# A change to a kernel

A Trainium2 kernel in Tile. Each change is traced through the code before it is run; then its result is given, and at the end why.

## The kernel

This version passes the check below. Parts that the changes do not touch are left out, as marked.

~~~python
import heapq
import itertools
import math
from collections import defaultdict, deque
from contextlib import ExitStack
import numpy as np
import concourse.bass as bass
import concourse.tile as tile
from concourse import mybir
from concourse.masks import make_identity
from concourse._compat import with_exitstack
F = mybir.dt.float32
I32 = mybir.dt.int32
AF = mybir.ActivationFunctionType
ALU = mybir.AluOpType
AX = mybir.AxisListType
PSUM = bass.MemoryType.PSUM
DRAM = bass.MemoryType.DRAM
P = 128
S = 256
D = 256
H = 16
DH = 16
FF = 1024
NE = 8
HID = 64
# ... lines 27 to 30 left out
PE, DVE, ACT, POOL, SP = "PE", "DVE", "ACT", "POOL", "SP"
DMA = "DMA"
DVE2 = "DVE2"
# ... lines 34 to 40 left out
BF = mybir.dt.bfloat16
# ... lines 42 to 67 left out
        self.engine = None
# ... lines 69 to 138 left out
        start, engine, length = best(p, choices)
# ... lines 140 to 146 left out
        p.engine = uses[0]
        if engine in SETTING:
# ... lines 149 to 181 left out
def network(ctx: ExitStack, tc: tile.TileContext, a: dict, out: bass.AP):
    nc = tc.nc
    T = out.shape[0]
    B = T // S
    NT = T // P
    CAP = -(-T // 4)
    NSL = NE * CAP
    CBLK = min(512, CAP)
    QT_ = CBLK // P
    cst = ctx.enter_context(tc.tile_pool(name="cst", bufs=1))
    dpool = ctx.enter_context(tc.tile_pool(name="dpool", bufs=1, space=DRAM))
    h2buf = dpool.tile([T, D], F, name="h2buf")
# ... lines 194 to 200 left out
    ident = cst.tile([P, P], F, name="ident")
    make_identity(nc, ident)
    ones = cst.tile([P, P], F, name="ones")
    nc.gpsimd.memset(ones, 1.0)
    negh = cst.tile([P, 1], F, name="negh")
    nc.gpsimd.memset(negh, -0.5)
    cols = cst.tile([P, N_COLS], F, name="cols")
    nc.sync.dma_start(cols, a["cols"])
    condT = cst.tile([P, B], F, name="condT")
    nc.sync.dma_start(condT, a["condT"])
    L_all = cst.tile([P, NT, NE], F, name="L_all")
    styc = cst.tile([P, 2, B], F, name="styc")
    demc = cst.tile([P, B, 2], F, name="demc")
# ... lines 214 to 221 left out
    def load_w(pool, name, n, rows=D, tag=None):
        k = rows // P
# ... lines 224 to 235 left out
    def normalize(o, x2, mv, rstd):
        for t in range(2):
            nc.vector.tensor_scalar(
                o[:, t, :], x2[:, t, :], mv[:, t, 0:1], rstd[:, t : t + 1], ALU.subtract, ALU.mult
# ... lines 240 to 254 left out
    def project(ps, xT, w, n0=0):
        for t in range(2):
            for c in range(2):
                nc.tensor.matmul(
                    ps[:, t, :], xT[:, c, t * P : (t + 1) * P], w[:, c, n0 : n0 + D],
# ... lines 260 to 266 left out
    def get(r, name, shape=None, dtype=F):
        pool, own, turns = rings[r]
        yield turns
        return pool.tile(shape or own, dtype, name=name, tag=r)
    def back(r):
        return "back", rings[r][2]
# ... lines 273 to 275 left out
        ps = yield from get("mm", "mm", TS)
# ... lines 277 to 308 left out
    def condition_tables(l, w, style, demod, d2, n, at=0.0):
        yield None, at
# ... lines 311 to 319 left out
        w2 = yield from get("sh", "w2")
        s2 = sm.tile([P, 2, B], F, name="s2", bufs=2)
        ps = yield from get("mm", "mm", [P, 2, B])
# ... lines 323 to 333 left out
        nc.vector.tensor_mul(w2, w, w)
        nc.vector.tensor_mul(s2, style, style)
        ps = yield from get("mm", "mm", [P, 2, B])
        yield PE, 1.8
        for m in range(2):
            for c in range(2):
                nc.tensor.matmul(
                    ps[:, m, :], w2[:, c, m * P : (m + 1) * P], s2[:, c, :], start=(c == 0), stop=(c == 1)
# ... lines 342 to 350 left out
    def demodulation(demod, d2, b0, b1, after=None, at=0.0):
        if after is not None:
            yield "join", after
            yield None, at
# ... lines 355 to 377 left out
    W3 = [P, NT, NE]
    SLAB = P // NE
    NSB = -(-NT // SLAB)
    AT1 = 8
    i8b = cst.tile([P, P, 2], BF, name="i8b")
    prow = cst.tile([P, 1], F, name="prow")
    none = cst.tile([P, 1], F, name="none")
    place = cst.tile([P, CAP // P], F, name="place")
    ttb = cst.tile([P, NT], BF, name="ttb")
    rev = cst.tile([P, NE], F, name="rev")
    utb = cst.tile([P, P], BF, name="utb")
    e8b = cst.tile([P, NE], BF, name="e8b")
    oneb = cst.tile([P, 1], BF, name="oneb")
    before = cst.tile([P, NSB, NT * NE], BF, name="before")
    def numbers():
        yield None, 300.0
        io = yield from get("sh", "io", [P, P, 2], I32)
# ... lines 395 to 399 left out
        nc.vector.tensor_scalar(rev, io[:, :NE, 0], -1.0, float(NE), ALU.mult, ALU.add)
        yield back("sh")
        io = yield from get("sh", "io", [P, 2, P], I32)
        yield POOL, 0.3
        nc.gpsimd.iota(io[:, 0, :NT], [[1, NT]], base=0, channel_multiplier=0)
        nc.gpsimd.iota(io[:, 1, :1], [[1, 1]], base=0, channel_multiplier=1)
        yield ACT, 0.5
        nc.scalar.copy(ttb, io[:, 0, :NT])
        nc.scalar.copy(prow, io[:, 1, :1])
        nc.scalar.activation(none, io[:, 1, :1], AF.Copy, bias=float(T))
        yield POOL, 1.0
        nc.gpsimd.memset(oneb, 1.0)
        nc.gpsimd.affine_select(
            utb, oneb.to_broadcast([P, P]), [[1, P]], ALU.is_ge, 0.0, base=0, channel_multiplier=-1
        )
        nc.gpsimd.iota(io[:, 0, :NE], [[-1, NE]], base=P, channel_multiplier=1)
        yield DVE, 0.4
        nc.vector.tensor_single_scalar(io[:, 0, :NE], io[:, 0, :NE], NE - 1, ALU.bitwise_and)
        nc.vector.tensor_scalar(e8b, io[:, 0, :NE], 0.0, None, ALU.is_equal)
        nc.gpsimd.iota(io[:, 1, : CAP // P], [[P, CAP // P]], base=0, channel_multiplier=1)
        yield ACT, 0.3
        nc.scalar.copy(place, io[:, 1, : CAP // P])
        yield back("sh")
        for n in range(NSB):
            yield POOL, 1.2
            nc.gpsimd.affine_select(
                before[:, n, :], e8b.unsqueeze(1).to_broadcast(W3),
                [[NE, NT], [1, NE]], ALU.is_gt, 0.0, base=-P * n, channel_multiplier=-1,
            )
    NHI = NSL // P
    LATE = 2 * min(4, B)
    firsts = cst.tile([P, 2, NT], F, name="firsts")
    nths = cst.tile([P, 2, NT], F, name="nths")
# ... lines 433 to 439 stand in the diff
        revb = rev.unsqueeze(1).to_broadcast(shape)
        lg = L_all[:, a:b, :]
        mk = [mbs[:, k, a * NE : b * NE].rearrange("p (t e) -> p t e", e=NE) for k in range(2)]
        for k in range(2):
            e3 = yield from get("sh", "e3", shape)
            if k == 1:
                l2 = yield from get("sh", "lg", shape)
                yield DVE2, 0.1 + W * 0.0095
# ... lines 448 to 450 left out
            def each(v):
                return v.unsqueeze(2).to_broadcast(shape)
            for n in range(5):
                yield DVE2 if n in (1, 2, 4) else DVE, 0.1 + W * 0.0095
                if n == 0:
                    nc.vector.tensor_reduce(top, lg, AX.X, ALU.max)
                elif n == 1:
                    nc.vector.tensor_tensor(e3, lg, each(top), ALU.is_equal)
                elif n == 2:
                    nc.vector.tensor_tensor(e3, e3, revb, ALU.mult)
                elif n == 3:
                    nc.vector.tensor_reduce(first, e3, AX.X, ALU.max)
                else:
                    nc.vector.tensor_tensor(mk[k], each(first), revb, ALU.is_equal)
            yield back("sh")
        yield back("sh")
    def places_of(a, b):
# ... lines 468 to 473 stand in the diff
            for n in range(n0, n1):
                nc.tensor.matmul(
                    cps[: wide[n], k, n : n + 1], mbs[:, k, n * P : n * P + wide[n]], oneb, start=True, stop=True
                )
        for n in range(n0, n1):
            yield DVE, 0.15
            nc.vector.tensor_copy(cntb[: wide[n], :, n], cps[: wide[n], :, n])
        yield back("mm")
        step = 2 if 2 * W * NE <= 512 else 1
# ... lines 483 to 495 stand in the diff
            nc.vector.tensor_tensor(e3, loc, mbs[:, k0 : k0 + step, a * NE : b * NE], ALU.mult)
            yield back("mm")
            yield DVE, 0.1 + step * W * 0.0095
            nc.vector.tensor_reduce(
                nths[:, k0 : k0 + step, a:b], e3.rearrange("p k (t e) -> p k t e", e=NE), AX.X, ALU.add
            )
            yield back("sh")
    def tokens_of(a, b, wide, into):
        W = b - a
        shape = [P, 2, 2, W]
        f = yield from get("sh", "hf", shape)
        i = yield from get("sh", "hi", shape, I32)
        hl = yield from get("sh", "hl", shape, BF)
# ... lines 509 to 515 stand in the diff
        nc.vector.tensor_single_scalar(i[:, 1], i[:, 0], P - 1, ALU.bitwise_and)
        nc.vector.tensor_single_scalar(i[:, 0], i[:, 0], 7, ALU.logical_shift_right)
# ... lines 518 to 532 stand in the diff
        def by_place(ol, oh, o1, k, t, w, before):
            yield ACT, 0.15 + 0.125 * w
            nc.scalar.activation(oh[:, :, 1, :, :], o1, AF.Copy, scale=prow)
            yield back("sh")
            if before is not None:
                yield "join", before
            yield from product(ol, oh, k, t, w)
        for k in range(2):
            for t in range(0, W, AT1):
                w = min(AT1, W - t)
                ol = yield from get("sh", "ol", [P, w // 2, P, 2], BF)
                o1 = yield from get("sh", "o1", [P, w // 2, NHI, 2], BF)
                oh = yield from get(wide, "oh", [P, w // 2, 2, NHI, 2], BF)
                def each(v, n):
                    return v.rearrange("p (g i) -> p g i", i=2).unsqueeze(2).to_broadcast([P, w // 2, n, 2])
                numbers_ = i8b.unsqueeze(1).to_broadcast([P, w // 2, P, 2])
                yield DVE2, 0.08 + 0.067 * w
                nc.vector.tensor_tensor(o1, numbers_[:, :, :NHI, :], each(hl[:, 0, k, t : t + w], NHI), ALU.is_equal)
                yield DVE2, 0.08 + 0.067 * w
                nc.vector.tensor_tensor(ol, numbers_, each(hl[:, 1, k, t : t + w], P), ALU.is_equal)
                yield DVE2, 0.08 + 0.067 * w
                nc.vector.tensor_tensor(oh[:, :, 0, :, :], o1, each(ttb[:, a + t : a + t + w], NHI), ALU.mult)
                last = Part(by_place(ol, oh, o1, k, t, w, last))
                yield last
        yield back("sh")
        yield "join", last
    def routed_early(sequences):
        for p in sequences[: B - LATE // 2]:
            yield "join", p
        for step in (choices_of, places_of):
# ... lines 563 to 570 stand in the diff
    def rowA(name):
        o, n = ROWS_A[name]
        return rowsA[:, o : o + n]
    def weight(name, n, k=2, p=P):
        return wA.tile([p, k, n], F, name="w_" + name)
    wqkv = {l: weight(f"wqkv{l}", 3 * D) for l in (1, 2)}
    wout = {l: weight(f"wo{l}", D) for l in (1, 2)}
    wg1, wdn, wr = weight("wg1", P), weight("wdn", HID), weight("wr", NE)
    wg2 = wA.tile([P, D], F, name="wg2")
# ... lines 580 to 586 left out
    def constants():
# ... lines 588 to 594 left out
        ps = yield from get("mm", "mm", [P, D])
# ... lines 596 to 606 left out
        nc.gpsimd.affine_select(hsel, ones[:, :8], [[-DH, 8]], ALU.is_ge, 0.0, base=0, channel_multiplier=1)
        nc.gpsimd.affine_select(hsel, hsel, [[DH, 8]], ALU.is_ge, 0.0, base=DH - 1, channel_multiplier=-1)
        yield DVE, 0.2
        nc.vector.tensor_reduce(evens, hsel.rearrange("p (i e) -> p e i", e=2), AX.X, ALU.add)
# ... lines 611 to 614 left out
    sums = {}
# ... lines 616 to 630 left out
    sm = pa.enter_context(tc.tile_pool(name="sm", bufs=8))
    vaug_turn = {1: Turns(1), 2: Turns(1)}
    answered = [Turns(0) for _ in range(B)]
    def windows(kk, j0, n):
        v = kk[:, :, j0 * DH : j0 * DH + D]
        return bass.AP(v.tensor, v.offset, [v.ap[0], v.ap[1], (DH, n), (1, D)])
    def head_softmax_attention(kk, o0, b, exact):
# ... lines 638 to 642 left out
        def weights(t, j0, n, t1=None):
            ts = slice(t, t + 1 if t1 is None else t1)
# ... lines 645 to 649 left out
            return bass.AP(v.tensor, v.offset + 9 * 0 + 8 + 8 * (j0 - 8), [v.ap[0], v.ap[1], (8, n), (9, H)])
        for j0 in range(0, 9, 4):
# ... lines 652 to 655 left out
            yield DVE2, 0.57 * n if w == D else 0.4
            nc.vector.tensor_tensor(
                pr, kk[:, :, :w].unsqueeze(2).to_broadcast([P, 2, n, w]), windows(kk, j0, n)[:, :, :, :w], ALU.mult
            )
            for t in range(2):
                yield DVE, 0.3 * n if w == D else 0.26
                nc.vector.tensor_reduce(
                    e[:, t, j0 : j0 + n, :] if exact
                    else e[:, t, 8 : 8 + w // DH, j0 : j0 + n].rearrange("p h j -> p j h"),
                    pr[:, t].rearrange("p j (h d) -> p j h d", d=DH), AX.X, ALU.add,
# ... lines 666 to 672 left out
        if exact:
# ... lines 674 to 677 left out
            nc.vector.tensor_reduce(mx, e.rearrange("p t j h -> p t h j"), AX.X, ALU.max)
            nc.vector.tensor_tensor(e, e, mx.unsqueeze(2).to_broadcast([P, 2, H, H]), ALU.subtract)
# ... lines 680 to 692 left out
        if exact:
            yield DVE, 1.5
            nc.vector.tensor_reduce(rs, e.rearrange("p t j h -> p t h j"), AX.X, ALU.add)
        else:
            rs2 = sm.tile([P, 2, H], F, name="rs2", bufs=3)
            yield DVE, 1.5
            nc.vector.tensor_reduce(rs, e[:, :, 8:, :8], AX.X, ALU.add)
            nc.vector.tensor_reduce(rs2, weights(0, 8, 8, 2).rearrange("p t j h -> p t h j"), AX.X, ALU.add)
# ... lines 701 to 703 left out
        def summed(t, one, two):
# ... lines 705 to 710 left out
            for n in (4, 2):
                yield DVE2, 0.1 + 0.27 * n
                nc.vector.tensor_tensor(one[:, :n], one[:, :n], one[:, n : 2 * n], ALU.add)
            yield DVE2, 0.8
            nc.vector.tensor_tensor(o0[:, t, :], one[:, 0], one[:, 1], ALU.add)
            o = o0[:, t, :].rearrange("p (h d) -> p h d", h=H)
            nc.vector.tensor_tensor(o, o, rs[:, t].unsqueeze(2).to_broadcast([P, H, DH]), ALU.mult)
            yield back("hp")
        if b < 2:
            acc = yield from get("mm", "mm", [P, 2, D])
            for t in range(2):
                for j0 in (0, 8):
                    pr = yield from get("hp", "hprod2")
                    yield DVE2, 2.3
                    nc.vector.tensor_tensor(
                        pr.rearrange("p j (h d) -> p j h d", d=DH),
                        weights(t, j0, 8)[:, 0].unsqueeze(3).to_broadcast([P, 8, H, DH]),
# ... lines 728 to 737 left out
                nc.vector.tensor_tensor(
                    o0[:, t, :].rearrange("p (h d) -> p h d", h=H), acc[:, t, :].rearrange("p (h d) -> p h d", h=H),
                    rs[:, t].unsqueeze(2).to_broadcast([P, H, DH]), ALU.mult,
# ... lines 741 to 744 left out
        for t in range(2):
            prs = []
            for j0 in (8, 0):
                pr = yield from get("hp", "hprod2")
                prs.append(pr)
                yield DVE2, 2.3
                nc.vector.tensor_tensor(
                    pr.rearrange("p j (h d) -> p j h d", d=DH),
                    weights(t, j0, 8)[:, 0].unsqueeze(3).to_broadcast([P, 8, H, DH]),
# ... lines 754 to 761 left out
    def cosine_queries_and_keys(hT, qT, kT):
        bqk = rowA("bqk1").rearrange("p (h d) -> p h d", d=DH)
        def normed(qk, n2):
# ... lines 765 to 767 left out
            yield DVE2, 0.7
            nc.vector.tensor_tensor(qk, qk, n2.unsqueeze(2).to_broadcast([P, 2 * H, DH]), ALU.mult)
        yield "stage", "queries by token"
        halves = []
        for t in range(2):
# ... lines 773 to 788 left out
            nc.vector.tensor_reduce(n2, sq, AX.X, ALU.add)
# ... lines 790 to 816 left out
        ps = yield from get("mm", "mm", TS)
# ... lines 818 to 827 left out
        ps = yield from get("mm", "mm", TS)
# ... lines 829 to 871 left out
        ps = yield from get("mm", "mm", TS)
# ... lines 873 to 877 left out
    def attention(l, hT, b, exact, beside=None):
# ... lines 879 to 893 left out
        if exact and l == 2:
            both = yield from get("hp", "both")
# ... lines 896 to 982 left out
        ps = yield from get("mm", "mm", TS)
# ... lines 984 to 1004 left out
    def adapter_weights(b, wd, wu):
        yield "stage", "adapter's weights"
        yield "join", adapter_part
        g1 = yield from get("sh", "dgbb", [P, 2 * HID])
        g2 = yield from get("sh", "ugbb", [P, 2 * D])
# ... lines 1010 to 1038 left out
    def add_bo2(c2):
        yield "stage", "bias"
        yield POOL, 1.3
        nc.gpsimd.tensor_tensor(c2, c2, rowA("bo2").unsqueeze(1).to_broadcast([P, 2, D]), ALU.add)
# ... lines 1043 to 1045 left out
    def sequence(b, exact):
# ... lines 1047 to 1058 left out
        ps = yield from get("mm", "mm", TS)
# ... lines 1060 to 1068 left out
        ps = yield from get("mm", "mm", [P, 2, D])
# ... lines 1070 to 1073 left out
        nc.scalar.copy(
            kk.rearrange("p t (r d) -> p t r d", r=2), ps.unsqueeze(2).to_broadcast([P, 2, 2, D])
# ... lines 1076 to 1085 left out
        ps = yield from get("mm", "mm", TS)
# ... lines 1087 to 1119 left out
        ps = yield from get("mm", "mm", [P, 2, D])
# ... lines 1121 to 1132 left out
        ps = yield from get("mm", "mm", TS)
# ... lines 1134 to 1146 left out
        ps = []
# ... lines 1148 to 1151 left out
        for t in range(2):
            r = slice(t * HID, (t + 1) * HID)
# ... lines 1154 to 1172 left out
        ps = yield from get("mm", "mm", [P, 2, D])
# ... lines 1174 to 1187 left out
        nc.sync.dma_start(h2buf[b * S : (b + 1) * S, :].rearrange("(t p) d -> p t d", p=P), xh)
        hT = yield from transposed(xh, "hT", scale=lambda c: col("ln2g", c), bias=lambda c: col("ln2b", c))
        yield back("sh")
        ps = yield from get("mm", "mm", [P, 2, NE])
# ... lines 1192 to 1213 left out
    again = wA.tile([1, 1], I32, name="again")
    def smallest(g, r):
# ... lines 1216 to 1219 left out
        nc.vector.tensor_scalar(okay, r, 1e-20, None, ALU.is_ge)
        yield DVE2, 0.5
        nc.vector.scalar_tensor_tensor(okay, r, 1e20, okay, ALU.is_le, ALU.mult)
        yield DVE, 0.4
        nc.vector.tensor_reduce(okmin[:, g : g + 1], okay, AX.XYZ, ALU.min)
        yield back("sh")
        yield back("sums")
    def moderate():
# ... lines 1228 to 1239 left out
        ps = yield from get("mm", "mm", [P, B // NR])
# ... lines 1241 to 1243 left out
        nc.vector.tensor_reduce(oksum, ps[0:1, :], AX.X, ALU.add)
# ... lines 1245 to 1259 left out
    wD = pb.enter_context(tc.tile_pool(name="wD", bufs=1))
# ... lines 1261 to 1265 left out
    sm = pb.enter_context(tc.tile_pool(name="smD", bufs=8))
    g12 = wD.tile([P, 2, NT], F, name="g12")
    gslot = wD.tile([P, NHI], F, name="gslot")
    grow = wD.tile([P, NHI], I32, name="grow")
    row = wD.tile([P, NHI], I32, name="row")
    tok = wD.tile([P, NHI], I32, name="tok")
    w_eff = wD.tile([P, 2, FF], F, name="w_eff")
    w_con = wD.tile([P, 8, D], F, name="w_con")
    b_eff = wD.tile([P, 8], F, name="b_eff")
    rowsD = wD.tile([P, N_ROWS_D], F, name="rowsD")
# ... lines 1276 to 1278 left out
    qacc = wD.tile([P, 2, 2 * 4 + 3], F, name="qacc")
    aphr = wD.tile([P, D], F, name="aphr")
    waq = {n: wD.tile([P, 2, D], F, name="wa_" + n) for n in ("aq", "ak")}
    abq = {n: wD.tile([P, 2], F, name="ab_" + n) for n in ("aq", "ak")}
    wphi, aphi = waq["aq"], abq["aq"]
    phs = wD.tile([P, 1], F, name="phs")
    bvec = wD.tile([P, 2, B], F, name="bvec")
    wcat = wD.tile([P, 8, D], F, name="wcat")
    bcon = wD.tile([P, D], F, name="bcon")
    ids = wD.tile([P, 3, NT], I32, name="ids")
    keep = 1.0 - 0.2
    def bc(v):
        return v.unsqueeze(2).to_broadcast(W3)
    def column(name, dtype=F):
        return wD.tile([P, NT], dtype, name=name)
    def column_h(name, dtype=F):
        return wD.tile([P, NHI], dtype, name=name)
# ... lines 1296 to 1302 stand in the diff
        counted = Part(ends())
# ... lines 1304 to 1348 stand in the diff
        nc.vector.tensor_copy(ti, to[:, 0])
        nc.vector.scalar_tensor_tensor(tq, to[:, 0], float(P), to[:, 1], ALU.mult, ALU.add)
        nc.vector.tensor_single_scalar(ti, ti, 1, ALU.bitwise_and)
        yield DVE, 1.0
        nc.vector.scalar_tensor_tensor(grow, late, float(T), tq, ALU.mult, ALU.add)
        nc.vector.tensor_copy(rf, ti)
        nc.vector.scalar_tensor_tensor(rf, rf, 1.0 - P, to[:, 1], ALU.mult, ALU.add)
        nc.vector.tensor_add(rf, rf, tq)
        nc.vector.scalar_tensor_tensor(rf, rf, none, used, ALU.subtract, ALU.mult)
        nc.vector.tensor_scalar(row, rf, none, None, ALU.add)
    def gates():
# ... lines 1360 to 1365 stand in the diff
        nc.scalar.activation(pr, pr, AF.Exp)
        yield DVE, 1.2
        nc.vector.tensor_reduce(sm_, pr, AX.X, ALU.add)
        nc.vector.reciprocal(sm_, sm_)
        yield DVE2, 0.7
        nc.vector.tensor_tensor(pr, pr, bc(sm_), ALU.mult)
# ... lines 1372 to 1385 stand in the diff
            yield DVE, 1.2
            nc.vector.tensor_reduce(g, e3, AX.X, ALU.add)
            nc.vector.scalar_tensor_tensor(g, s_, float(CAP), g, ALU.is_le, ALU.mult)
            gk.append(g)
        yield DVE, 1.4
        nc.vector.tensor_add(den, gk[0], gk[1])
        nc.vector.tensor_scalar_max(den, den, float(np.finfo(np.float32).eps))
        nc.vector.reciprocal(den, den)
        for k in range(2):
# ... lines 1395 to 1397 left out
        ps = yield from get("mm", "mm", [P, P])
        yield PE, 0.2
        nc.tensor.transpose(ps[: 2 * NT, :], g12.rearrange("p k t -> p (k t)"), ident)
        gT = yield from get("sh", "g12T", [P, P])
        yield DVE, 0.3
        nc.vector.tensor_copy(gT[: 2 * NT, :], ps[: 2 * NT, :])
        yield back("mm")
        yield SP, 0.1
        nc.sync.dma_start(gbuf.rearrange("(r p) o -> r (p o)", p=P), gT[: 2 * NT, :])
        yield back("sh")
    lanes_w, lanes_b = Turns(2), Turns(4)
    hid_turn = Turns(2)
# ... lines 1410 to 1415 stand in the diff
        yield POOL, 1.1 * QT_
        for j in range(j0, j0 + QT_):
            nc.gpsimd.indirect_dma_start(
                gslot[:, j : j + 1], None, gbuf[:, :], bass.IndirectOffsetOnAxis(ap=grow[:, j : j + 1], axis=0)
            )
        yield None, 2.0
    def add_to_tokens(y, j0, n):
        for t in range(n):
            yield scatter_turn
            yield POOL, 1.6
            nc.gpsimd.indirect_dma_start(
                rrows[:, :], bass.IndirectOffsetOnAxis(ap=row[:, j0 + t : j0 + t + 1], axis=0), y[:, t, :], None,
# ... lines 1428 to 1433 left out
    def behind_gathers(t):
        yield "join", gathered
        yield POOL, 0.15
        nc.gpsimd.memset(t, 0.0)
    def load_expert(e, w):
        yield lanes_w
        w["w1"] = yield from get("big", "w1", [P, 2, FF])
        w["w2"] = yield from get("big", "w2", [P, 8, D])
        w["b2"] = yield from get("sh", "b2", [P, D])
        if e == 1:
# ... lines 1444 to 1449 stand in the diff
        nc.sync.dma_start(w["b2"], a["b2"][e : e + 1, :].to_broadcast([P, D]))
        yield DMA, 10.5
# ... lines 1452 to 1458 stand in the diff
            x = yield from get("sh", "xg")
            xg += [x[:, 0, :], x[:, 1, :]]
        yield POOL, 1.1 * QT_
# ... lines 1462 to 1468 stand in the diff
        yield DMA, 2.6
        yield None, 2.0
        if e == 0 and blk > 0:
            yield "join", turned_first
        hT = []
        for c in range(2):
            ps = yield from get("mm", "mm", [P, QT_, P])
            yield PE, 0.55
            for t in range(QT_):
                nc.tensor.transpose(ps[:, t, :], xg[t][:, c * P : (c + 1) * P], ident)
            h = yield from get("sh", "ehT", [P, CBLK])
# ... lines 1480 to 1485 left out
        if e == 0 and blk == 0:
# ... lines 1487 to 1493 left out
        last = e == NE - 1 and blk == CAP // CBLK - 1 and QT_ % 2 == 0
        wide = QT_ // 2 if last else QT_
        hid = []
        def relu(f, ps, c0):
            bcol = cols[:, C_B1 + 8 * e + f : C_B1 + 8 * e + f + 1]
            o = hid[f // 4][:, f % 4, c0 : c0 + wide * P]
            engine = yield (ACT, 0.1 + 0.15 * wide), (DVE, 0.1 + 0.16 * wide)
# ... lines 1501 to 1505 left out
        for q0 in range(0, QT_, wide):
            c0 = q0 * P
            rs = []
            for f in range(8):
                if q0 == 0 and f % 4 == 0:
                    h = yield from get("big", "hid", [P, 4, CBLK])
                    hid.append(h)
                ps = yield from get("mm", "bh", [P, wide * P])
                yield PE, 0.465 * wide
                for c in range(2):
                    nc.tensor.matmul(
                        ps, w["w1"][:, c, f * P : (f + 1) * P], hT[c][:, c0 : c0 + wide * P], start=(c == 0), stop=(c == 1)
# ... lines 1518 to 1520 left out
            if q0 + wide == QT_:
# ... lines 1522 to 1526 left out
            for t0 in range(q0, q0 + wide, each):
                n = min(each, QT_ - t0)
                ps = yield from get("mm", "by", [P, 2, D])
                for t in range(n):
                    yield PE, 3.72
                    for f in range(8):
                        nc.tensor.matmul(
                            ps[:, t, :], hid[f // 4][:, f % 4, (t0 + t) * P : (t0 + t + 1) * P], w["w2"][:, f, :],
# ... lines 1535 to 1538 left out
                nc.vector.tensor_add(ysb[:, :n, :], ps[:, :n, :], w["b2"].unsqueeze(1).to_broadcast([P, n, D]))
# ... lines 1540 to 1553 left out
        if blk == CAP // CBLK - 1:
# ... lines 1555 to 1559 left out
    def butterfly_stage(x, w, s, transposed):
# ... lines 1561 to 1569 left out
        for o, i, y in ((u, w5[..., 0, 0], t[0]), (v, w5[..., 0, 1], t[1]), (u, w5[..., 1, 0], t[2])):
            yield DVE2, 1.1
            nc.vector.tensor_tensor(y, o, i, ALU.mult)
        yield DVE2, 0.7
        nc.vector.tensor_tensor(u, t[0], t[1], ALU.add)
        yield DVE2, 1.1
        nc.vector.tensor_tensor(v, v, w5[..., 1, 1], ALU.mult)
        yield DVE2, 0.7
# ... lines 1578 to 1580 left out
    def butterflies(after):
# ... lines 1582 to 1584 left out
        yield from behind_gathers(w_eff[:, 0, 0:1])
# ... lines 1586 to 1600 left out
        ps = yield from get("mm", "mm", [P, 8])
# ... lines 1602 to 1624 left out
        for p in first_parts[: NG + 2]:
# ... lines 1626 to 1638 left out
    cw = wD.tile([P, 2, D], F, name="cw")
    wq = {n: wD.tile([P, 2, D], F, name="wq_" + n) for n in ("aq", "ak")}
    wav = wD.tile([P, 2, D], F, name="wav")
    wD_iw2 = wD.tile([P, 2, D], F, name="w_iw2")
    def last_weights():
        yield from behind_gathers(cw[:, 0, 0:1])
# ... lines 1645 to 1650 left out
    NG = B - direct
    gram = []
    grams = itertools.count()
    def answer(b):
        for p in blocks:
# ... lines 1656 to 1670 left out
        ps = yield from get("mm", "mm", TS)
# ... lines 1672 to 1701 left out
        else:
            for q, n in enumerate(("aq", "ak")):
# ... lines 1704 to 1717 left out
    def squares():
        for p in first_parts[:NG]:
            yield "join", p
        g0 = yield from get("big", "g0", [P, D + 1])
        g1 = yield from get("big", "g1", [P, P + 1])
# ... lines 1723 to 1759 left out
    def phi_weights():
        blk = yield from get("sh", "blk", [P, 2, P])
# ... lines 1762 to 1810 left out
        ps = yield from get("mm", "mm", TS)
# ... lines 1812 to 1819 left out
        ps = yield from get("mm", "mm", TS)
# ... lines 1821 to 1836 left out
        ps = yield from get("mm", "mm", TS)
# ... lines 1838 to 1886 left out
        nc.vector.tensor_reduce(smax, awr, AX.X, ALU.max, negate=True)
# ... lines 1888 to 1896 left out
        for g, k0 in enumerate((0, 2, 10)):
# ... lines 1898 to 1906 left out
        ps = yield from get("mm", "mm", TS)
# ... lines 1908 to 1923 left out
    def norms(before):
# ... lines 1925 to 1929 left out
        ps = yield from get("mm", "mm", TS)
        yield PE, 0.3
        nc.tensor.matmul(ps[:, 0, 0:2], ones, qs, start=True, stop=True)
        tot = wD.tile([P, 2], F, name="tot")
        rn = wD.tile([P, 2], F, name="rn")
# ... lines 1935 to 1945 left out
    def norm_rows():
        yield "join", norm_part
# ... lines 1948 to 1950 left out
        ps = yield from get("mm", "mm", TS)
# ... lines 1952 to 1966 left out
    def tables(b, gt):
        for n, q in (("pw", 0), ("ct", 1), ("ms", 2)):
            for t in range(2):
                j = 2 * b + t
                yield POOL, 1.1
                nc.gpsimd.indirect_dma_start(
                    gt[n][:, t, :], None, a[n + "gb"][:, :],
                    bass.IndirectOffsetOnAxis(ap=ids[:, q, j : j + 1], axis=0),
# ... lines 1975 to 1982 left out
    def modulated(engine, name, xh, gt, n, i, cost, o=None):
# ... lines 1984 to 1991 left out
    def side_part(xh, gt, n, i, name, into, engine=POOL):
# ... lines 1993 to 1999 left out
    def answer_out(b, begin, before):
# ... lines 2001 to 2003 left out
        if b < 2:
            yield from table_tiles(b, gt)
            yield "join", first_parts[-3]
# ... lines 2007 to 2014 left out
        yield None, 9.0 if b in (2, 3) else 2.0
        ps = yield from get("mm", "mm", [P, 2, D])
# ... lines 2017 to 2020 left out
        nc.vector.tensor_add(v, ps, rowD("bv").unsqueeze(1).to_broadcast([P, 2, D]))
        yield back("mm")
        for p in before:
            yield "join", p
        ph = yield from get("sh", "ph")
        ps = yield from get("mm", "mm", [P, 2, D])
# ... lines 2027 to 2029 left out
        yield "join", rows_part
        yield DVE, 0.7
        nc.vector.tensor_add(ph, ps, aphr.unsqueeze(1).to_broadcast([P, 2, D]))
# ... lines 2033 to 2035 left out
        s_ = sm.tile([P, 2, H], F, name="s_")
        rs = sm.tile([P, 2, H], F, name="rs_")
        yield DVE, 1.1
        nc.vector.tensor_reduce(
            s_.rearrange("p t h -> p (t h)"), ph.rearrange("p t (h m) -> p (t h) m", m=DH), AX.X, ALU.add
        )
        nc.vector.tensor_scalar_mul(s_, s_, phs)
        nc.vector.reciprocal(rs, s_)
# ... lines 2044 to 2046 left out
        for f in (s_, rs):
            yield DVE, 0.7
            nc.vector.tensor_tensor(vh, vh, f.rearrange("p t h -> p (t h)").unsqueeze(2).to_broadcast(SB), ALU.mult)
# ... lines 2050 to 2061 left out
        late = b < 3
        pt = Part(side_part(xh, gt, "ct", 2, "t", cT, DVE if late else POOL))
        ps_ = Part(side_part(xh, gt, "ms", 0, "s", cT, DVE if late else POOL))
        if not late:
# ... lines 2066 to 2068 left out
        if late:
# ... lines 2070 to 2074 left out
        ps = yield from get("mm", "mm", TS)
# ... lines 2076 to 2078 left out
        engine = yield (DVE, 0.7), (ACT, 0.6)
# ... lines 2080 to 2090 left out
        ps = yield from get("mm", "mm", TS)
        for m in range(2):
            yield PE, 3.5
            for i, (n, k0) in enumerate((("x", 6), ("t", 2), ("s", 4), ("h", 0))):
                for c in range(2):
                    nc.tensor.matmul(
                        ps[:, m, :], wcat[:, k0 + c, m * P : (m + 1) * P], cT[n][:, c, :],
# ... lines 2098 to 2106 left out
        ps = yield from get("mm", "mm", [P, 2, D])
# ... lines 2108 to 2112 left out
        nc.vector.tensor_add(u, ps, rowD("intb2").unsqueeze(1).to_broadcast([P, 2, D]))
# ... lines 2114 to 2116 left out
        ps = yield from get("mm", "mm", TS)
# ... lines 2118 to 2121 left out
        engine = yield (DVE, 0.9), (ACT, 1.0)
# ... lines 2123 to 2133 left out
        yield "join", matrices
# ... lines 2135 to 2155 left out
        nc.gpsimd.tensor_tensor(x3, x3, bcon.unsqueeze(1).to_broadcast([P, 2, D]), ALU.add)
        for p in gs:
            yield "join", p
        ps = yield from get("mm", "do", [P, 2, D])
# ... lines 2160 to 2175 left out
    routed = Part(routing())
    loads, blocks = [], []
    for e in range(NE):
        w = {}
        loads.append(Part(load_expert(e, w)))
        for blk in range(CAP // CBLK):
            blocks.append(Part(expert_block(e, blk, w, loads[-1], routed)))
    lanes_c, lanes_d = Turns(6), Turns(4)
    weights_part = Part(last_weights())
    matrices = Part(butterflies([]))
    table_part = Part(small_tables())
    first_parts = [Part(answer(b)) for b in range(B)]
    square_part = Part(squares() if NG > 0 else iter(()))
    norm_part = Part(norms([*first_parts, square_part, table_part]))
    rows_part = Part(norm_rows())
# ... lines 2191 to 2197 stand in the diff
    pb.close()
def _layout(i):
    x = np.asarray(i["x"])
    B = x.shape[0]
    T = B * S
    g = {k: np.asarray(v) for k, v in i.items()}
    cc = np.ascontiguousarray
    a = {}
    a["x"] = cc(x.reshape(T, D))
# ... lines 2207 to 2211 left out
    a["ids"] = cc(np.stack(ids, axis=1))
# ... lines 2213 to 2230 left out
    cols.append(g["L0_ffn_b1"].reshape(8 * NE, P).T)
# ... lines 2232 to 2235 left out
    one = np.zeros((2, *bq2.shape), np.float32)
# ... lines 2237 to 2240 left out
    a["cols"] = cc(np.concatenate(cols, axis=1))
# ... lines 2242 to 2256 left out
    a["wqkv1"] = cc(
        np.concatenate([placed(g["L0_attn_Wq"].T), placed(g["L0_attn_Wk"].T), g["L0_attn_Wv"].T], axis=1)
    )
    a["wqkv2"] = cc(np.concatenate([placed(g["L0_ffn_wq"]), placed(g["L0_ffn_wk"]), g["L0_ffn_wv"]], axis=1))
# ... lines 2261 to 2263 left out
    a["wg2"] = cc(np.repeat(g["L0_attn_Wg2"].T, DH, axis=1)[:, turned])
    a["wdn"] = cc(g["L0_cond2_down_project"])
    a["wup"] = cc(g["L0_cond2_up_project"])
    a["dgb"] = cc(np.concatenate([g["L0_cond2_down_gamma"], g["L0_cond2_down_beta"]], axis=1))
    a["ugb"] = cc(np.concatenate([g["L0_cond2_up_gamma"], g["L0_cond2_up_beta"]], axis=1))
    a["wr"] = cc(g["L0_ffn_wr"])
    a["w1"] = cc(g["L0_ffn_w1"])
    a["w2"] = cc(g["L0_ffn_w2"])
# ... lines 2272 to 2277 left out
    blk = np.zeros((D, P), np.float32)
    for h in range(H):
        blk[h * DH : (h + 1) * DH, (h % 8) * DH : (h % 8 + 1) * DH] = g["L1_attn_weights"][h].T
    a["ablk"] = blk
    a["pwgb"] = cc(np.concatenate([g["L1_cond2_pw_g"], g["L1_cond2_pw_b"]], axis=1))
    a["ctgb"] = cc(
        np.concatenate([g["L1_cond2_cp_g"], g["L1_cond2_cp_b"], g["L1_cond2_tm_g"], g["L1_cond2_tm_b"]], axis=1)
    )
    a["msgb"] = cc(np.concatenate([g["L1_cond2_ms_g"], g["L1_cond2_ms_b"]], axis=1))
# ... lines 2287 to 2297 left out
def kernel(**inputs):
# ... lines 2299 to 2306 left out
    B = given["condT"].shape[1]
# ... lines 2308 to 2312 left out
~~~

## The check

Each version is built for the chip and then run in the instruction-level simulator with its race detector on. The run must end, and the outputs must be finite and agree with the reference within bounds. A version can fail by a data race, a semaphore race, a deadlock, NaN or inf, wrong values, a read of memory that it has not written, or a refusal by the build. The simulator fills memory that was never written with NaN and refuses most reads of bytes that still belong to an earlier tile. Tile gives a tile its slot at its first write; tiles of one tag take their slots in the order in which the code first writes them, while other ready work may be reordered; a deadlock over slots is found when the kernel is built.

## Change 1, to the kernel above

~~~diff
--- before.py
+++ after.py
@@ -433,7 +433,8 @@
     tops = cst.tile([P, 2, NT], F, name="tops")
     mbs = cst.tile([P, 2, NT * NE], BF, name="mbs")
     cntb = cst.tile([P, 2, NSB], BF, name="cntb")
-    early = cst.tile([P, 2, 2 * NHI], F, name="early")
+    early = cst.tile([P, 2, NHI], F, name="early")
+    etok = cst.tile([P, NHI], I32, name="etok")
     def choices_of(a, b):
         W = b - a
         shape = [P, W, NE]
@@ -468,6 +469,7 @@
         W = b - a
         n0, n1 = a // SLAB, -(-b // SLAB)
         wide = [(min(b, (n + 1) * SLAB) - n * SLAB) * NE for n in range(n1)]
+        rows = [slice(max(0, a - n * SLAB) * NE, wide[n]) for n in range(n1)]
         cps = yield from get("mm", "cnt", [P, 2, NSB])
         yield PE, 0.07 * 2 * (n1 - n0)
         for k in range(2):
@@ -483,13 +485,20 @@
         for k0 in range(0, 2, step):
             shape = [P, step, W * NE]
             loc = yield from get("mm", "loc", shape)
-            yield PE, (1 + n1) * step * (0.05 + W * 0.0065)
+            yield PE, (1 + n1 - n0) * step * 1.5 * (0.05 + W * 0.0065)
             for i in range(step):
                 nc.tensor.matmul(loc[:, i, :], utb, mbs[:, k0 + i, a * NE : b * NE], start=True, stop=False)
-                for n in range(n1):
+                for n in range(n0, n1):
+                    r = rows[n]
+                    w = r.stop - r.start
+                    if k0 + i == 1:
+                        nc.tensor.matmul(
+                            loc[:, i, :].rearrange("p (t e) -> p t e", e=NE), cntb[r, 0, n : n + 1].to_broadcast([w, P]),
+                            e8b[r].unsqueeze(1).to_broadcast([w, W, NE]), start=False, stop=False,
+                        )
                     nc.tensor.matmul(
-                        loc[:, i, :], cntb[: wide[n], k0 + i, n : n + 1].to_broadcast([wide[n], P]),
-                        before[: wide[n], n, a * NE : b * NE], start=False, stop=(n == n1 - 1),
+                        loc[:, i, :], cntb[r, k0 + i, n : n + 1].to_broadcast([w, P]),
+                        before[r, n, a * NE : b * NE], start=False, stop=(n == n1 - 1),
                     )
             e3 = yield from get("sh", "e3", shape)
             yield DVE, 0.1 + step * W * 0.0095
@@ -509,7 +518,8 @@
         nth = nths[:, :, a:b]
         yield DVE, 1.3
         nc.vector.tensor_scalar(f[:, 0], nth, float(CAP), float(2 * NSL), ALU.is_gt, ALU.mult)
-        for k, (op, at) in enumerate(((ALU.add, NE * CAP - 1), (ALU.subtract, (NE + 1) * CAP))):
+        op, at = (ALU.add, NE * CAP - 1) if a == 0 else (ALU.subtract, (NE + 1) * CAP)
+        for k in range(2):
             nc.vector.scalar_tensor_tensor(f[:, 1, k], firsts[:, k, a:b], -float(CAP), nth[:, k], ALU.mult, op)
             nc.vector.scalar_tensor_tensor(i[:, 0, k], f[:, 1, k], float(at), f[:, 0, k], ALU.add, ALU.add)
         yield DVE, 0.8
@@ -518,15 +528,16 @@
         nc.vector.tensor_copy(hl, i)
         yield back("sh")
         yield back("sh")
-        tps = yield from get("mm", "tps", [P, 2, 2 * NHI])
+        tps = yield from get("mm", "tps", [P, 2, NHI])
         into.append(tps)
         last = None
         def product(ol, oh, k, t, w):
             yield PE, 0.135 * w
             for i in range(w):
                 nc.tensor.matmul(
-                    tps[:, k, :], ol[:, i // 2, :, i % 2], oh[:, i // 2, :, :, i % 2].rearrange("p a h -> p (a h)"),
-                    start=(t + i == 0), stop=(t + i == W - 1),
+                    tps.rearrange("p a h -> p (a h)"), ol[:, i // 2, :, i % 2],
+                    oh[:, i // 2, :, :, i % 2].rearrange("p a h -> p (a h)"),
+                    start=(k == 0 and t + i == 0), stop=(k == 1 and t + i == W - 1),
                 )
             yield back("sh")
             yield back(wide)
@@ -563,8 +574,9 @@
             yield from step(0, NT - LATE)
         got = []
         yield from tokens_of(0, NT - LATE, "kk", got)
-        yield DVE, 0.8
+        yield DVE, 0.6
         nc.vector.tensor_copy(early, got[0])
+        nc.vector.scalar_tensor_tensor(etok, early[:, 0], float(P), early[:, 1], ALU.mult, ALU.add)
         yield back("mm")
     rowsA = wA.tile([P, N_ROWS_A], F, name="rowsA")
     nc.scalar.dma_start(rowsA, a["rows_a"].to_broadcast([P, N_ROWS_A]))
@@ -1296,7 +1308,8 @@
     rest = []
     late = column_h("late")
     used = column_h("used")
-    cc = wD.tile([P, 2, NE], F, name="cc")
+    of_early, of_late = column_h("of_early"), column_h("of_late")
+    cc = wD.tile([P, 2, 2, NE], F, name="cc")
     def routing():
         yield from choices_of(NT - LATE, NT)
         yield from places_of(NT - LATE, NT)
@@ -1304,45 +1317,68 @@
         yield counted
         got = []
         yield from tokens_of(NT - LATE, NT, "big", got)
-        both = yield from get("sh", "both", [P, 2, 2, NHI])
         to = wD.tile([P, 2, NHI], F, name="to")
         yield "join", counted
-        yield DVE, 0.75
-        nc.vector.tensor_add(both.rearrange("p k a h -> p k (a h)"), got[0], early)
+        yield DVE, 0.4
+        nc.vector.tensor_tensor(to, got[0], of_late.unsqueeze(1).to_broadcast([P, 2, NHI]), ALU.mult)
         yield back("mm")
         yield DVE2, 1.0
-        nc.vector.tensor_tensor(to, both[:, 1], late.unsqueeze(1).to_broadcast([P, 2, NHI]), ALU.mult)
-        nc.vector.tensor_add(to, to, both[:, 0])
+        nc.vector.tensor_tensor(early, early, of_early.unsqueeze(1).to_broadcast([P, 2, NHI]), ALU.mult)
+        nc.vector.tensor_add(to, to, early)
         yield DVE, 0.3
         nc.vector.scalar_tensor_tensor(tok, to[:, 0], float(P), to[:, 1], ALU.mult, ALU.add)
-        yield back("sh")
         rest.append(Part(gates()))
         yield rest[-1]
         rest.append(Part(slots(to)))
         yield rest[-1]
     def ends():
-        ps = yield from get("mm", "mm", [P, 2, NE])
-        yield PE, 0.5
-        for k in range(2):
-            for n in range(NSB):
-                w = min(SLAB, NT - n * SLAB) * NE
-                nc.tensor.matmul(
-                    ps[:, k, :], cntb[:w, k, n : n + 1].to_broadcast([w, P]), e8b[:w],
-                    start=(n == 0), stop=(n == NSB - 1),
-                )
+        ps = yield from get("mm", "mm", [P, 2, 2, NE])
+        yield PE, 0.6
+        border = NT - LATE
+        for c, (a, b) in enumerate(((0, border), (border, NT))):
+            n0, n1 = a // SLAB, -(-b // SLAB)
+            for k in range(2):
+                for n in range(n0, n1):
+                    r = slice(max(0, a - n * SLAB) * NE, (min(b, (n + 1) * SLAB) - n * SLAB) * NE)
+                    nc.tensor.matmul(
+                        ps[:, c, k, :], cntb[r, k, n : n + 1].to_broadcast([r.stop - r.start, P]), e8b[r],
+                        start=(n == n0), stop=(n == n1 - 1),
+                    )
         yield DVE, 0.15
         nc.vector.tensor_copy(cc, ps)
         yield back("mm")
-        from_ = wD.tile([P, NE], F, name="from_")
+        all_ = wD.tile([P, 2, NE], F, name="all_")
+        ends_ = wD.tile([P, 4, NE], F, name="ends_")
+        first_end, early_end, late_start, second_end = (ends_[:, i] for i in range(4))
+        room = wD.tile([P, NE], F, name="room")
+        kept = wD.tile([P, 2, NE], F, name="kept")
         E3 = [P, NE, CAP // P]
-        yield DVE, 1.0
-        nc.vector.tensor_scalar(from_, cc[:, 1, :], -1.0, float(CAP), ALU.mult, ALU.add)
-        for o, v in ((late, cc[:, 0, :]), (used, from_)):
+        g = yield from get("sh", "reached", [P, 4, NHI])
+        yield DVE, 1.8
+        nc.vector.tensor_add(all_, cc[:, 0], cc[:, 1])
+        nc.vector.tensor_scalar(room, all_[:, 0], float(CAP), -1.0, ALU.min, ALU.mult)
+        nc.vector.tensor_scalar(room, room, float(CAP), None, ALU.add)
+        nc.vector.tensor_scalar(first_end, cc[:, 0, 0], float(CAP), None, ALU.min)
+        nc.vector.tensor_tensor(kept[:, 0], cc[:, 0, 1], room, ALU.min)
+        nc.vector.tensor_tensor(kept[:, 1], all_[:, 1], room, ALU.min)
+        nc.vector.tensor_add(early_end, first_end, kept[:, 0])
+        nc.vector.tensor_add(second_end, first_end, room)
+        nc.vector.tensor_add(late_start, early_end, room)
+        nc.vector.tensor_tensor(late_start, late_start, kept[:, 1], ALU.subtract)
+        yield DVE, 1.9
+        for i in range(4):
             nc.vector.tensor_tensor(
-                o.rearrange("p (e h) -> p e h", e=NE), place.unsqueeze(1).to_broadcast(E3),
-                v.unsqueeze(2).to_broadcast(E3), ALU.is_ge,
+                g[:, i].rearrange("p (e h) -> p e h", e=NE), place.unsqueeze(1).to_broadcast(E3),
+                ends_[:, i].unsqueeze(2).to_broadcast(E3), ALU.is_ge,
             )
-        nc.vector.scalar_tensor_tensor(used, late, 0.0, used, ALU.is_equal, ALU.max)
+        g1, g2, g3, g4 = (g[:, i] for i in range(4))
+        nc.vector.tensor_copy(of_late, g3)
+        nc.vector.tensor_scalar(of_early, g2, -1.0, 1.0, ALU.mult, ALU.add)
+        nc.vector.tensor_add(used, of_early, of_late)
+        nc.vector.tensor_tensor(late, g1, g2, ALU.subtract)
+        nc.vector.tensor_add(late, late, g3)
+        nc.vector.tensor_tensor(late, late, g4, ALU.subtract)
+        yield back("sh")
     def slots(to):
         ti, tq, rf = column_h("ti", I32), column_h("tq"), column_h("rf")
         yield DVE, 0.9
@@ -1360,6 +1396,7 @@
         pr = yield from get("sh", "pr", W3)
         e3 = yield from get("sh", "e3", W3)
         sm_, den = column("sm_"), column("den")
+        both = wD.tile([P, NE], F, name="both")
         yield DVE2, 0.7
         nc.vector.tensor_tensor(pr, L_all, bc(tops[:, 0, :]), ALU.subtract)
         yield ACT, 2.0
@@ -1372,14 +1409,24 @@
         gk = []
         for k in range(2):
             m = mbs[:, k, :].rearrange("p (t e) -> p t e", e=NE)
-            s_ = nths[:, k, :]
-            if k == 1:
-                s_ = column("s1")
-                yield DVE2, 0.7
-                nc.vector.tensor_tensor(e3, m, cc[:, 0, :].unsqueeze(1).to_broadcast(W3), ALU.mult)
-                yield DVE, 0.9
-                nc.vector.tensor_reduce(s_, e3, AX.X, ALU.add)
-                nc.vector.tensor_add(s_, s_, nths[:, k, :])
+            s_ = column(f"s{k}")
+            yield DVE2, 0.8
+            border = NT - LATE
+            if k == 0:
+                nc.vector.memset(e3[:, :border], 0.0)
+                o = cc[:, 0, 0, :]
+            else:
+                nc.vector.tensor_tensor(
+                    e3[:, :border], m[:, :border], cc[:, 1, 0, :].unsqueeze(1).to_broadcast([P, border, NE]), ALU.mult
+                )
+                nc.vector.tensor_add(both, cc[:, 0, 0], cc[:, 0, 1])
+                o = both
+            nc.vector.tensor_tensor(
+                e3[:, border:], m[:, border:], o.unsqueeze(1).to_broadcast([P, LATE, NE]), ALU.mult
+            )
+            yield DVE, 0.9
+            nc.vector.tensor_reduce(s_, e3, AX.X, ALU.add)
+            nc.vector.tensor_add(s_, s_, nths[:, k, :])
             g = column(f"g{k}")
             yield DVE2, 0.7
             nc.vector.tensor_tensor(e3, pr, m, ALU.mult)
@@ -1410,6 +1457,7 @@
     scatter_turn = Turns(1)
     scatters = []
     def slot_gates(j0):
+        yield "join", routed
         for p in rest:
             yield "join", p
         yield None, 2.0
@@ -1444,6 +1492,8 @@
             yield from behind_gathers(w["w1"][:, 0, 0:1])
         yield SP, 0.1
         nc.sync.dma_start(w["w1"], a["w1"][e].rearrange("(c p) f -> p c f", p=P))
+        if e == 0:
+            yield from behind_gathers(w["w2"][:, 0, 0:1])
         yield SP, 0.1
         nc.sync.dma_start(w["w2"], a["w2"][e].rearrange("(f p) d -> p f d", p=P))
         yield SP, 0.1
@@ -1452,7 +1502,9 @@
         yield None, 2.0
     def expert_block(e, blk, w, loaded, routed):
         yield lanes_b
-        yield "join", routed
+        ahead = blk < (CAP - LATE * P) // CBLK
+        if not ahead:
+            yield "join", routed
         s0 = e * CAP + blk * CBLK
         xg = []
         for t in range(0, QT_, 2):
@@ -1462,7 +1514,7 @@
         for t in range(QT_):
             j = s0 // P + t
             nc.gpsimd.indirect_dma_start(
-                xg[t], None, h2buf[:, :], bass.IndirectOffsetOnAxis(ap=tok[:, j : j + 1], axis=0)
+                xg[t], None, h2buf[:, :], bass.IndirectOffsetOnAxis(ap=(etok if ahead else tok)[:, j : j + 1], axis=0)
             )
         if e == 0 and blk == 0:
             yield gathered
@@ -2191,7 +2243,7 @@
     norm = {}
     with tc.manual_schedule():
         side_by_side(
-            [routed, loads[0], blocks[0], loads[1], matrices, *blocks[1:], weights_part, *loads[2:], table_part, *first_parts, square_part, norm_part, rows_part]
+            [loads[0], blocks[0], blocks[1], routed, loads[1], matrices, *blocks[2:], weights_part, *loads[2:], table_part, *first_parts, square_part, norm_part, rows_part]
             + [Part(answer_out(b, first_parts[-10] if b < 2 else norm_part, [norm_part])) for b in range(B)],
             LAGS_D,
         )
~~~

### Trace

1. The hunks, in order.
- `early` shrinks to [P,2,NHI]; new I32 `etok`.
- `places_of`: new `rows[n]`, a partition slice starting at `max(0, a - n*SLAB)*NE`.
- `loc` matmuls run over n0..n1 on `cntb[r]`, `before[r]`, with an extra `e8b[r]` matmul for choice 1.
- `tokens_of`: slot direction is set by `a == 0` and no longer by k.
- `tps` becomes [P,2,NHI], with one group over both k.
- `etok` is computed from `early`.
- `cc` becomes [P,2,2,NE]; new `of_early`, `of_late`.
- `routing` masks both tables; `ends` has four groups in one "mm" tile, and "sh" tile `g`.
- `gates`: new `both`, new offsets for `s_`.
- `slot_gates` joins `routed`.
- Expert 0: memset on `w2` behind the gathers.
- `expert_block`: `ahead` blocks skip the join and use `etok`.
- The `side_by_side` order changes.

2. Sizes. B is not printed. `ps[: 2 * NT, :]` bounds NT at 64, and `blocks[1]` with `ahead` suits B=32: NT=64, CAP=2048, NHI=128, CBLK=512, LATE=8, SLAB=16, NSB=4, border=56. Since 56 = 3·16+8, the border cuts slab 3 in half. B=16 gives border 24 = 16+8, the same cut.

3. `places_of(0,56)`: n0=0, n1=4, wide=[128,128,128,64], rows = 0:128 three times, then 0:64. W·NE=448, so step=1, and `loc` is 448 fp32 in one bank. For k0=0: `utb` with start, four `before` matmuls, stop at n=3. For k0=1 each n also adds the first-choice counts through `e8b[r]`. Are the counts written? `cntb[: wide[n], :, n]` is copied for n=0..3 just above, exactly the rows read. `nths[1]` is now early firsts plus rank among early seconds.

4. `places_of(56,64)`: n0=3, n1=4, wide[3]=128, rows[3]=64:128. `cntb[:128,:,3]` is rewritten, with rows 0:64 recomputed from the same `mbs` columns. W·NE=64, step=2. Order: `utb` (rows 0:128), `cntb[64:128]`; then `utb` with start, and two matmuls on 64:128. The second start clears bits of a finished group only. Both operands start at partition 64, a legal tile row. Each neighbouring pair is either the full array with a half of it, or the same half twice. No disjoint pair stands side by side here.

5. Slot numbers. `first` = NE − e. Early: −CAP(NE−e) + nth + NE·CAP − 1 = e·CAP + nth − 1, rising from place 0. Late: −CAP(NE−e) − nth + (NE+1)CAP = (e+1)CAP − nth, falling from place 2047. Within one call nth is unique per expert over both k, so one accumulation group over k adds no two tokens into a slot. `tps` is 256 fp32; start at (k=0,t=0,i=0), stop at (k=1, t+i=W−1), and the `last` joins chain the products in order.

6. Masks in `ends`, by example: early firsts 400, early seconds 500, late firsts 70, late seconds 60. all_0=470, room=1578, first_end=400, kept=(500,560), early_end=900, second_end=1978=2048−70, late_start=900+1578−560=1918=1978−60. `late` = g1−g2+g3−g4 is 1 on [400,900) and [1918,1978), the second choices. On overflow with room=520: kept=(500,520), so 20 late seconds stay, as token order demands. `used` = of_early+of_late is at most 1 because late_start ≥ early_end. The arithmetic holds.

7. `gates`. k=0: early offset 0 by `memset(e3[:, :border], 0.0)`, late offset `cc[:,0,0]`. k=1: early adds `cc[:,1,0]`; late adds early firsts and early seconds, with late firsts already inside `nths`. All NT columns of `e3` are written before the reduce, and `both` is written before its read.

8. `ahead`: blk < (2048−1024)//512 = 2, places 0..1023. Can a late token land there? An expert receives each of the 1024 late tokens at most once, so late places are ≥1024. `etok` is written in `routed_early` right after `tensor_copy(early, got[0])`; the in-place `early *= of_early` comes later and touches the same tile, which Tile tracks. Empty slots give token 0, a valid row, and get `row = none` through `used`. `rest` is filled before `slot_gates` reads it because of `yield "join", routed`.

9. Rings. Load 0 holds `w1`, `w2` of "big" and waits for `gathered`; block 0 raises it after its gathers, which need only "sh" tiles, so that wait is met. Blocks 0 and 1 can hold `hid` while `routed` needs `oh` from "big". The ring depths and the use of `slot_gates` are in lines left out, so no cycle is claimed.

10. The matmuls of `ends`. `ps` is [P,2,2,NE], 32 fp32 = 128 bytes, one bank; M=128, so every matmul writes all four quadrants. PE sequence:
- c=0,k=0: n=0,1,2 on rows 0:128, n=3 on `r` = 0:64, into `ps[:,0,0,:]`.
- c=0,k=1: the same, ending with rows 0:64 into `ps[:,0,1,:]`.
- c=1,k=0: n=3 only, `r` = slice(8·8, 128) = 64:128, start and stop, into `ps[:,1,0,:]`.
- c=1,k=1: rows 64:128 into `ps[:,1,1,:]`.
The groups follow one another, so the starts clear only finished groups. The question is the pair at the c border: K=64 at tile row 0, directly followed by K=64 at tile row 64. The Trainium skill, page "TensorE: Matmul & The Clock Gate", states that the row tile follows the operands' start partition and that matmuls in distinct row groups run concurrently; they start and end in order but overlap.

11. Does anything separate the pair? The Trainium skill, page "PSUM — Partial Sum Buffer", states that different row tiles may not access one bank at once, that software must synchronise them, and that two such writes of one tiling mode into one bank and quadrant raise the collision error at four or more fp32 columns; these write eight. Both matmuls stand in one loop after a single `yield PE, 0.6`, with no other instruction between them and one tile as target. Tile gives two TensorE instructions queue order only, which does not cover row tiles. The old `ends` always read `cntb[:w]` and `e8b[:w]` from partition 0, so this pair is new. No printed line closes it.

12. Weighing. Values, written bytes and indices close in steps 3 to 8. A ring deadlock would be met earlier, at build, but no printed line establishes one. The pair in step 10 is emitted on every schedule: rows 0:64 into `ps[:,0,1,:]` and rows 64:128 into `ps[:,1,0,:]`, same bank, unordered. The forecast is a PSUM bank conflict between two row tiles, reported as a data race.

Verdict before the run: it fails with a data race (chance of passing: 27 in 100).

### Result

The version failed with a data race.

~~~text
PsumBankConflict: PSUM bank conflict (core 0): PE WRITE(mm_33221) and the earlier PE WRITE(mm_33221) both use PSUM bank 2, partitions 0-31, and nothing orders them: the earlier instruction is PE instruction #6985 and engine PE is only synchronized with PE instructions through #6955. PSUM collision: two Tensor Engine matmuls from different row tiles (stationary operands at SBUF partitions 0 and 64, tiling mode 64x128) write the same PSUM bank quadrant (partitions 0-127 and 0-127) without ordering. The PE array runs different row tiles of one tiling mode concurrently; on trn2 this is NRT error 1004 (PSUM_COLLISION) at 4 or more fp32 columns per matmul and silently wrong sums at 1-2 columns.
Prior Instruction I-33237 :  PE Matmult out=[dt.float32@mm_33221_set+8:[[32, 128], [1, 8]]] in=[dt.bfloat16@e8b_98_set:[[8, 64], [1, 8]], dt.bfloat16@cntb_105_set+7:[[8, 64], [0, 128]]] start_tensor_calc=False stop_tensor_calc=True tile_size=(64, 128) tile_position=(0, 0) ldweights=False 
Current Instruction I-33238 :  PE Matmult out=[dt.float32@mm_33221_set+16:[[32, 128], [1, 8]]] in=[dt.bfloat16@e8b_98_set+512:[[8, 64], [1, 8]], dt.bfloat16@cntb_105_set+515:[[8, 64], [0, 128]]] start_tensor_calc=True stop_tensor_calc=True tile_size=(64, 128) tile_position=(64, 0) ldweights=False 
~~~

## Trying a fix

Steps 10 and 11 found it: I-33237 is rows 0:64 into `ps[:, 0, 1, :]`, I-33238 rows 64:128 into `ps[:, 1, 0, :]`, both in bank 2. Late counts need no upper row tile: sum all rows from partition 0, then subtract the early counts.

~~~diff
--- before.py
+++ after.py
@@ -1336,5 +1336,5 @@
         yield PE, 0.6
         border = NT - LATE
-        for c, (a, b) in enumerate(((0, border), (border, NT))):
+        for c, (a, b) in enumerate(((0, border), (0, NT))):
             n0, n1 = a // SLAB, -(-b // SLAB)
             for k in range(2):
@@ -1347,4 +1347,5 @@
         yield DVE, 0.15
         nc.vector.tensor_copy(cc, ps)
+        nc.vector.tensor_tensor(cc[:, 1], cc[:, 1], cc[:, 0], ALU.subtract)
         yield back("mm")
         all_ = wD.tile([P, 2, NE], F, name="all_")
~~~

Every `r` in `ends` now starts at partition 0, so no matmul there uses the tile at row 64. The pair of rows 0:64 followed by the full array already passed between the two early groups. The counts are integers, exact in fp32, so the difference restores `cc[:, 1]`. No tile, ring turn or yield changes. What remains is a later fault in the ahead gathers or masks that this stop hid. Chance of passing: 77 in 100.

The patched version passed the check.

The run confirms that `ends` no longer sets two row tiles against each other in one bank, and that the subtracted counts give correct values; the patched version was not run on a chip. The patch cures the fault: every `r` there starts at partition 0. It keeps the whole change and gives up only the short late sum, since those groups now take four slabs, six more matmuls, under the unchanged `yield PE, 0.6`.

## Why change 1 failed

The rule comes from the Trainium skill, page "PSUM — Partial Sum Buffer": different row tiles must not access one bank at once, and software must order them. By that page a chip is harmed too: error 1004 at four or more columns, and here there are eight (not run on a chip). Before the change, `cntb[:w, k, n : n + 1]` and `e8b[:w]` always started at partition 0, so queue order was enough.

The trace in hindsight. Steps 10 and 11 decided it and hold. Step 2 guessed B=32; the `cntb` row of 8 elements (NSB=4) and the cut at partition 64 confirm NT=64 and border 56. Step 9 rested on left-out ring depths; the build found no deadlock, and the patched version keeps the same yields and ring turns. The slot, mask and gate lines of steps 5 to 8 stand unchanged in the patched version, whose outputs agreed with the reference in the simulator. The trace named no second fault, and none showed.

To carry over. When a change makes matmul operands start at a partition other than 0, list the matmuls that write each PSUM bank and check whether two on disjoint partition ranges, such as 0:64 and 64:128, write the same bank and quadrant with only queue order between them.
